# Order of the Vector engine's work in the drain steps of the cross-attention score loop, `cross_scores`

A Trainium2 kernel in raw Bass, reviewed for correctness before it was run.

## The reference

~~~python
import numpy as np
import jax
import jax.numpy as jnp
def _softmax(x, axis=-1):
    return jax.nn.softmax(x, axis=axis)
def _gelu(x):
    return jax.nn.gelu(x, approximate=True)
def _silu(x):
    return jax.nn.silu(x)
def _sigmoid(x):
    return jax.nn.sigmoid(x)
def _layernorm(x, axis=-1, eps=1e-05):
    m = jnp.mean(x, axis=axis, keepdims=True)
    v = jnp.var(x, axis=axis, keepdims=True)
    return (x - m) / jnp.sqrt(v + eps)
def _scatter_add(tgt, idx, src, axis=0):
    return tgt.at[idx].add(src)
def _segment_sum(src, seg, n):
    return jax.ops.segment_sum(src, seg, n)
kernel_name = 'mk_decoder_preln_d1_seqx_r4_b41b0b'
def setup_inputs(seed: int=0):
    np.random.seed(seed)
    _w = jnp.asarray
    def _rec_inputs():
        import jax
        import jax.numpy as jnp
        _rk = jax.random.key(seed)
        x = 7.22e-05 + 1 * jax.random.normal(jax.random.fold_in(_rk, 1), (2, 512, 512), jnp.float32)
        _lenS = 512 - jax.random.randint(jax.random.fold_in(_rk, 7), (2,), 0, max(1, 512 // 4) + 1, jnp.int32)
        _lenS2 = 1024 - jax.random.randint(jax.random.fold_in(_rk, 8), (2,), 0, max(1, 1024 // 4) + 1, jnp.int32)
        _ctx_2048P = jax.random.normal(jax.random.fold_in(_rk, 11), (2, 16, 512), jnp.float32)
        _ctx_2048c = jax.random.dirichlet(jax.random.fold_in(_rk, 511), 0.3 * jnp.ones((16,), jnp.float32), (2, 1024))
        _ctx_2048t = jnp.einsum('bsk,bkd->bsd', _ctx_2048c, _ctx_2048P)
        _ctx_2048t = _ctx_2048t * jax.lax.rsqrt(jnp.mean(jnp.square(_ctx_2048t)) + 1e-12) * 0.953939
        ctx_2048 = -0.000514642 + 1.00011 * (_ctx_2048t + 0.3 * jax.random.normal(jax.random.fold_in(_rk, 611), (2, 1024, 512), jnp.float32))
        return (x, ctx_2048)
    x, ctx_2048 = _rec_inputs()
    def _L0_attn_setup():
        import jax, jax.numpy as jnp
        import numpy as np
        B, T, HID = (1, 512, 512)
        H = 16
        D = HID // H
        EPS = 1e-05
        def _layer_norm(x, eps=1e-05):
            mu = jnp.mean(x, axis=-1, keepdims=True)
            var = jnp.mean((x - mu) ** 2, axis=-1, keepdims=True)
            return (x - mu) * jax.lax.rsqrt(var + eps)
        def _feature_map(x, gamma, beta):
            return _layer_norm(x * gamma + beta)
        key = jax.random.key(seed)
        ks = jax.random.split(key, 8)
        s = HID ** (-0.5)
        return {'hidden_states': jax.random.normal(ks[0], (B, T, HID), jnp.float32), 'Wq': jax.random.normal(ks[1], (HID, HID), jnp.float32) * s, 'Wk': jax.random.normal(ks[2], (HID, HID), jnp.float32) * s, 'Wv': jax.random.normal(ks[3], (HID, HID), jnp.float32) * s, 'Wo': jax.random.normal(ks[4], (HID, HID), jnp.float32) * s, 'gamma': 1.0 + 0.1 * jax.random.normal(ks[5], (D,), jnp.float32), 'beta': 0.1 * jax.random.normal(ks[6], (D,), jnp.float32)}
    _L0_attn_all = _L0_attn_setup()
    _L0_attn_in = {k: v for k, v in _L0_attn_all.items() if k in ('Wq', 'Wk', 'Wv', 'Wo', 'gamma', 'beta')}
    del _L0_attn_all
    def _L0_xattn_setup():
        import jax, jax.numpy as jnp
        import numpy as np
        D_MODEL = 512
        NUM_HEADS = 16
        HEAD_DIM = D_MODEL // NUM_HEADS
        def _fq_sym(x, axis):
            s = jnp.max(jnp.abs(x), axis=axis, keepdims=True) / 127.0
            s = jnp.maximum(s, 1e-08)
            q = jnp.clip(jnp.round(x / s), -127.0, 127.0) * s
            return x + jax.lax.stop_gradient(q - x)
        def _fq_unsigned(x, axis):
            s = jnp.max(x, axis=axis, keepdims=True) / 255.0
            s = jnp.maximum(s, 1e-08)
            q = jnp.clip(jnp.round(x / s), 0.0, 255.0) * s
            return x + jax.lax.stop_gradient(q - x)
        key = jax.random.key(seed)
        ks = jax.random.split(key, 8)
        B, N, M, C = (2, 512, 128, D_MODEL)
        return {'x': jax.random.normal(ks[0], (B, N, C), jnp.float32), 'cond': jax.random.normal(ks[1], (B, M, C), jnp.float32), 'Wq': jax.random.normal(ks[2], (C, C), jnp.float32) * 0.02, 'bq': jnp.zeros((C,), jnp.float32), 'Wkv': jax.random.normal(ks[3], (C, 2 * C), jnp.float32) * 0.02, 'bkv': jnp.zeros((2 * C,), jnp.float32), 'Wp': jax.random.normal(ks[4], (C, C), jnp.float32) * 0.02, 'bp': jnp.zeros((C,), jnp.float32)}
    _L0_xattn_all = _L0_xattn_setup()
    _L0_xattn_in = {k: v for k, v in _L0_xattn_all.items() if k in ('Wq', 'bq', 'Wkv', 'bkv', 'Wp', 'bp')}
    del _L0_xattn_all
    def _L0_ffn_setup():
        import jax, jax.numpy as jnp
        import numpy as np
        E = 8
        K = 2
        C = 512
        I = 352
        IS = I * 2
        B, T = (2, 512)
        key = jax.random.key(seed)
        ks = jax.random.split(key, 9)
        s = 0.02
        return {'x': jax.random.normal(ks[0], (B, T, C), dtype=jnp.float32), 'gate_w': jax.random.normal(ks[1], (E, C), dtype=jnp.float32) * s, 'w1': jax.random.normal(ks[2], (E, I, C), dtype=jnp.float32) * s, 'w2': jax.random.normal(ks[3], (E, I, C), dtype=jnp.float32) * s, 'w3': jax.random.normal(ks[4], (E, C, I), dtype=jnp.float32) * s, 'sw1': jax.random.normal(ks[5], (IS, C), dtype=jnp.float32) * s, 'sw2': jax.random.normal(ks[6], (IS, C), dtype=jnp.float32) * s, 'sw3': jax.random.normal(ks[7], (C, IS), dtype=jnp.float32) * s}
    _L0_ffn_all = _L0_ffn_setup()
    _L0_ffn_in = {k: v for k, v in _L0_ffn_all.items() if k in ('gate_w', 'w1', 'w2', 'w3', 'sw1', 'sw2', 'sw3')}
    del _L0_ffn_all
    return {'x': x, 'ctx_2048': ctx_2048, 'L0_attn_Wq': _L0_attn_in['Wq'], 'L0_attn_Wk': _L0_attn_in['Wk'], 'L0_attn_Wv': _L0_attn_in['Wv'], 'L0_attn_Wo': _L0_attn_in['Wo'], 'L0_attn_gamma': _L0_attn_in['gamma'], 'L0_attn_beta': _L0_attn_in['beta'], 'L0_xattn_Wq': _L0_xattn_in['Wq'], 'L0_xattn_bq': _L0_xattn_in['bq'], 'L0_xattn_Wkv': _L0_xattn_in['Wkv'], 'L0_xattn_bkv': _L0_xattn_in['bkv'], 'L0_xattn_Wp': _L0_xattn_in['Wp'], 'L0_xattn_bp': _L0_xattn_in['bp'], 'L0_ffn_gate_w': _L0_ffn_in['gate_w'], 'L0_ffn_w1': _L0_ffn_in['w1'], 'L0_ffn_w2': _L0_ffn_in['w2'], 'L0_ffn_w3': _L0_ffn_in['w3'], 'L0_ffn_sw1': _L0_ffn_in['sw1'], 'L0_ffn_sw2': _L0_ffn_in['sw2'], 'L0_ffn_sw3': _L0_ffn_in['sw3']}
def reference(x, ctx_2048, L0_attn_Wq, L0_attn_Wk, L0_attn_Wv, L0_attn_Wo, L0_attn_gamma, L0_attn_beta, L0_xattn_Wq, L0_xattn_bq, L0_xattn_Wkv, L0_xattn_bkv, L0_xattn_Wp, L0_xattn_bp, L0_ffn_gate_w, L0_ffn_w1, L0_ffn_w2, L0_ffn_w3, L0_ffn_sw1, L0_ffn_sw2, L0_ffn_sw3):
    import jax
    import jax.numpy as jnp
    def _L0_attn_ref(hidden_states, Wq, Wk, Wv, Wo, gamma, beta):
        import jax, jax.numpy as jnp
        import numpy as np
        B, T, HID = (1, 512, 512)
        H = 16
        D = HID // H
        EPS = 1e-05
        def _layer_norm(x, eps=1e-05):
            mu = jnp.mean(x, axis=-1, keepdims=True)
            var = jnp.mean((x - mu) ** 2, axis=-1, keepdims=True)
            return (x - mu) * jax.lax.rsqrt(var + eps)
        def _feature_map(x, gamma, beta):
            return _layer_norm(x * gamma + beta)
        b, t, _ = hidden_states.shape
        q = (hidden_states @ Wq.T).reshape(b, t, H, D)
        k = (hidden_states @ Wk.T).reshape(b, t, H, D)
        v = (hidden_states @ Wv.T).reshape(b, t, H, D)
        q = _feature_map(q, gamma, beta)
        k = _feature_map(k, gamma, beta)
        q = q * D ** (-0.5)
        attn = jnp.einsum('bqhd,bkhd->bhqk', q, k) ** 2
        mask = jnp.tril(jnp.ones((t, t), dtype=bool))
        attn = jnp.where(mask, attn, 0.0)
        o = jnp.einsum('bhqk,bkhd->bqhd', attn, v)
        z = jnp.sum(attn, axis=-1)
        o = o / (jnp.swapaxes(z, 1, 2)[..., None] + EPS)
        o = o.reshape(b, t, H * D)
        return o @ Wo.T
    def _L0_xattn_ref(x, cond, Wq, bq, Wkv, bkv, Wp, bp):
        import jax, jax.numpy as jnp
        import numpy as np
        D_MODEL = 512
        NUM_HEADS = 16
        HEAD_DIM = D_MODEL // NUM_HEADS
        def _fq_sym(x, axis):
            s = jnp.max(jnp.abs(x), axis=axis, keepdims=True) / 127.0
            s = jnp.maximum(s, 1e-08)
            q = jnp.clip(jnp.round(x / s), -127.0, 127.0) * s
            return x + jax.lax.stop_gradient(q - x)
        def _fq_unsigned(x, axis):
            s = jnp.max(x, axis=axis, keepdims=True) / 255.0
            s = jnp.maximum(s, 1e-08)
            q = jnp.clip(jnp.round(x / s), 0.0, 255.0) * s
            return x + jax.lax.stop_gradient(q - x)
        B, N, C = x.shape
        H, hd = (NUM_HEADS, HEAD_DIM)
        q = (x @ Wq + bq).reshape(1, B * N, H, hd)
        kv = (cond @ Wkv + bkv).reshape(1, -1, 2, H, hd)
        k, v = (kv[:, :, 0], kv[:, :, 1])
        scale = 1.0 / np.sqrt(hd).astype(np.float32)
        q = jnp.transpose(q * scale, (0, 2, 1, 3))
        k = jnp.transpose(k, (0, 2, 1, 3))
        v = jnp.transpose(v, (0, 2, 1, 3))
        q = _fq_sym(q, axis=-1)
        k = _fq_sym(k, axis=-1)
        v = _fq_sym(v, axis=2)
        attn = jnp.einsum('bhqd,bhkd->bhqk', q, k)
        attn = jax.nn.softmax(attn.astype(jnp.float32), axis=-1)
        attn = _fq_unsigned(attn, axis=-1)
        out = jnp.einsum('bhqk,bhkd->bhqd', attn, v)
        out = jnp.transpose(out, (0, 2, 1, 3)).reshape(B, N, C)
        return out @ Wp + bp
    def _L0_ffn_ref(x, gate_w, w1, w2, w3, sw1, sw2, sw3):
        import jax, jax.numpy as jnp
        import numpy as np
        E = 8
        K = 2
        C = 512
        I = 352
        IS = I * 2
        B, T = (2, 512)
        Bq, Tq, Cq = x.shape
        xf = x.reshape(-1, Cq)
        logits = xf @ gate_w.T
        probs = jax.nn.softmax(logits.astype(jnp.float32), axis=-1)
        topk_p, topk_i = jax.lax.top_k(probs, K)
        comb = (jax.nn.one_hot(topk_i, E, dtype=jnp.float32) * topk_p[..., None]).sum(axis=1).astype(x.dtype)
        h1 = jnp.einsum('nc,eic->eni', xf, w1)
        h2 = jnp.einsum('nc,eic->eni', xf, w2)
        h = jax.nn.silu(h1) * h2
        eo = jnp.einsum('eni,eci->enc', h, w3)
        y = jnp.einsum('enc,ne->nc', eo, comb).reshape(Bq, Tq, Cq)
        sh = jax.nn.silu(xf @ sw1.T) * (xf @ sw2.T) @ sw3.T
        return y + sh.reshape(Bq, Tq, Cq)
    x = x + _L0_attn_ref(_layernorm(x, axis=-1), L0_attn_Wq, L0_attn_Wk, L0_attn_Wv, L0_attn_Wo, L0_attn_gamma, L0_attn_beta)
    x = x + _L0_xattn_ref(_layernorm(x, axis=-1), ctx_2048, L0_xattn_Wq, L0_xattn_bq, L0_xattn_Wkv, L0_xattn_bkv, L0_xattn_Wp, L0_xattn_bp)
    x = x + _L0_ffn_ref(_layernorm(x, axis=-1), L0_ffn_gate_w, L0_ffn_w1, L0_ffn_w2, L0_ffn_w3, L0_ffn_sw1, L0_ffn_sw2, L0_ffn_sw3)
    return x
_drawn_inputs = setup_inputs
def setup_inputs(seed=0):
    import zlib
    import numpy as np
    out = dict(_drawn_inputs(seed))
    spreads = {'L0_xattn_bq': (0.0, 0.8), 'L0_xattn_bkv': (0.0, 0.1), 'L0_xattn_bp': (0.0, 0.1)}
    factors = {'L0_xattn_Wq': 7.973,
     'L0_ffn_gate_w': 5.63,
     'L0_ffn_w1': 4.838,
     'L0_ffn_w2': 4.734,
     'L0_ffn_w3': 4.749,
     'L0_ffn_sw1': 4.129,
     'L0_ffn_sw2': 4.053,
     'L0_ffn_sw3': 4.039}
    for name, (base, spread) in spreads.items():
        noise = np.random.default_rng([zlib.crc32(name.encode()), seed]).standard_normal(out[name].shape)
        drawn = base * np.exp(spread * noise) if base else spread * noise
        out[name] = jnp.asarray(drawn.astype(out[name].dtype))
    for name, factor in factors.items():
        out[name] = (out[name] * factor).astype(out[name].dtype)
    return out
~~~

## The kernel before

This version deadlocked:

~~~text
DeadlockException: Deadlock detected!
simulate(): machine quiescent with 37 timeline(s) still parked — deadlock:
  core 0 I-4489: parked on SemWait { wait: SyncWait { sync_type: semaphore, id: 194, ant_name: Some("cs_moved"), wait_mode: sem_ge_imm, wait_value: Some(127), wait_reg: None }, receive_overhead_ns: 8 }
  core 0 I-4881: parked on SemWait { wait: SyncWait { sync_type: semaphore, id: 193, ant_name: Some("cs_pairs_ok"), wait_mode: sem_ge_imm, wait_value: Some(127), wait_reg: None }, receive_overhead_ns: 4 }
  core 0 I-5465: parked on SemWait { wait: SyncWait { sync_type: semaphore, id: 194, ant_name: Some("cs_moved"), wait_mode: sem_ge_imm, wait_value: Some(127), wait_reg: None }, receive_overhead_ns: 11 }
  core 0 I-6765: parked on DeviceAcquire { device: Engine { engine: PE, component: WAIT_STAGE }, role: OTHER, parts: DeviceParts { mask: 65535, mode: 0 } }
  core 0 I-6765: parked on SemWait { wait: SyncWait { sync_type: semaphore, id: 197, ant_name: Some("cs_out_read"), wait_mode: sem_ge_imm, wait_value: Some(125), wait_reg: None }, receive_overhead_ns: 29 }
  core 0 I-6766: parked on DeviceAcquire { device: Engine { engine: PE, component: WAIT_STAGE }, role: OTHER, parts: DeviceParts { mask: 65535, mode: 0 } }
  core 0 I-6767: parked on DeviceAcquire { device: Engine { engine: PE, component: WAIT_STAGE }, role: OTHER, parts: DeviceParts { mask: 65535, mode: 0 } }
[cut]
~~~

Parts that the change does not touch are left out, as marked.

~~~python
from contextlib import ExitStack
from math import log
import concourse.bass as bass
from concourse import mybir
F32 = mybir.dt.float32
F32R = mybir.dt.float32r
BF16 = mybir.dt.bfloat16
F16 = mybir.dt.float16
U8 = mybir.dt.uint8
U32 = mybir.dt.uint32
I32 = mybir.dt.int32
ALU = mybir.AluOpType
ACT = mybir.ActivationFunctionType
AX_X = mybir.AxisListType.X
ABSMAX = bass.bass_isa.ReduceOp.absmax
P = 128
B, S, C = 2, 512, 512
TOKENS = B * S
TT = TOKENS // P
H, D = 16, 32
CK = C // P
HG = C // P
GH = P // D
BT = S // P
KEYS = 2 * 1024
KT = KEYS // P
LN_EPS = 1e-05
ATT_EPS = 1e-05
MAGIC = 12582912.0
QMAX = 127.0
PMAX = 255.0
LN_PMAX = log(PMAX)
SELF_SCALED = 3
Q_FLOOR = 1e-08
def row_halves(ap, n):
    return ap.rearrange("p (n w) -> p n w", n=n)
def constants(nc, ctx):
    def sb(name, shape, dt):
        return ctx.enter_context(nc.sbuf_tensor(name, shape, dt))
# ... lines 40 to 46 left out
    made = ctx.enter_context(nc.semaphore("const_made"))
# ... lines 48 to 64 left out
Z_TURNS = [("z", 0), ("z", 1), ("z", 2), ("q", 0), ("k", 0), ("z", 3), ("q", 1), ("k", 1), ("z", 4), ("q", 2), ("k", 2),
           ("z", 5), ("q", 3), ("k", 3), ("q", 4), ("k", 4), ("z", 6), ("z", 7), ("q", 5), ("k", 5), ("q", 6), ("k", 6),
           ("q", 7), ("k", 7)]
RING = 6
PARTS = 3
def turn_of(what, n):
    return Z_TURNS.index((what, n))
def self_attention(nc, x_dram, w_dram, gamma_dram, beta_dram, ctxT_dram, raw0, raw0_in, wkv_dram, wkv_in, stage, x_res,
                   ident, mask, minus_half, slots_dram, mv_out):
    with ExitStack() as ctx:
        def sb(name, shape, dt):
            return ctx.enter_context(nc.sbuf_tensor(name, shape, dt))
        def psum(name, shape, dt):
            return ctx.enter_context(nc.psum_tensor(name, shape, dt))
        made = []
        def sem(name):
            made.append(ctx.enter_context(nc.semaphore("sa_" + name)))
# ... lines 82 to 145 left out
        masked = sem("masked")
        av_ok = sem("av_ok")
        nd_read = sem("nd_read")
        o32_ok = sem("o32_ok")
        ohi_ok = sem("ohi_ok")
        olo_ok = sem("olo_ok")
        out_ok = sem("out_ok")
        out_read = sem("out_read")
        block = ctx.enter_context(nc.Block(no_gpsimd_drain=True))
        x_tiles = x_dram.rearrange("(t p) c -> p t c", p=P)
        STEPS = HG * PARTS
# ... lines 157 to 162 left out
        ROUNDS = [slice(0, 1), slice(1, 2), slice(2, 4), slice(4, 6), slice(6, TT)]
# ... lines 164 to 170 left out
        def _(sp):
# ... lines 172 to 192 left out
            sp.dma_start(wkv_part(stage, 0), wkv[:, :, 0:C]).then_inc(wkv_in[0], 16)
            sp.wait_ge(av_ok, B * HG * BT)
            sp.dma_start(wkv_part(stage, 1), wkv[:, :, C:2 * C]).then_inc(wkv_in[1], 16)
            sp.wait_ge(slots_zero, 16)
# ... lines 197 to 233 left out
        def _(act):
# ... lines 235 to 265 left out
            def squares(n):
                for part in range(PARTS):
                    if n:
                        act.wait_ge(av_ok, (n - 1) * BT + (BT if part == PARTS - 1 else part + 1))
                    cols = slice(part * P, S) if part < PARTS - 1 else slice(0, 3 * P)
                    for j in range(GH):
# ... lines 272 to 321 left out
        def _(v_):
# ... lines 323 to 327 left out
            def statistics(r):
                tiles = ROUNDS[r]
                v_.wait_ge(x_in[r], 16)
                for t in range(tiles.start, tiles.stop):
                    link(nc.vector.bn_stats(stats[:, t % 2, :], x_res[:, t, :]))
                    link(nc.vector.bn_aggr(mv[:, t, :], stats[:, t % 2, :]))
                nc.vector.tensor_scalar(ve[:, tiles], mv[:, tiles, 1], LN_EPS, None, ALU.add).then_inc(ve_ok, 1)
            def norm(n):
                v_.wait_ge(rstd_ok, round_of(n) + 1)
# ... lines 337 to 375 left out
            def take_sums(n):
                v_.wait_ge(av_ok, BT * (n + 1))
                nc.vector.tensor_scalar(rec[:, :], den[:, :], ATT_EPS, None, ALU.add).then_inc(nd_read, 1)
                nc.vector.tensor_copy(num_sb[:, :], num[:, :]).then_inc(nd_read, 1)
            def divide(n):
# ... lines 381 to 387 left out
            def add_out(n):
                v_.wait_ge(out_ok, n + 1)
                nc.vector.tensor_tensor(x_res[:, n, :], x_res[:, n, :], out_bank(n)[:, :], ALU.add).then_inc(out_read, 1)
            statistics(0)
            norm(0)
# ... lines 393 to 454 left out
            for n in range(BT):
                add_out(n)
            v_.wait_ge(out_read, BT)
            for t in range(BT):
                link(nc.vector.bn_stats(stats[:, t % 2, :], x_res[:, t, :]))
# ... lines 460 to 466 left out
        def _(pe):
# ... lines 468 to 524 left out
            def values(step):
# ... lines 526 to 529 left out
                for kt in ((0,), (1,), (2, 3))[part]:
# ... lines 531 to 535 left out
                    for j in range(GH):
                        rows = slice(D * j, D * (j + 1))
                        ins = nc.tensor.matmul(den[rows, kt * P:S], ones[:, :], spread(kt, j),
                                               start=(kt == 0), stop=(kt == BT - 1))
                    ins.then_inc(av_ok, 1)
            def attention(b, tiles):
                first, end = b * STEPS, (b + 1) * STEPS
                pe.wait_ge(qkT_read, 2 * BT * (b + 1))
                pe.wait_ge(zlo_ok, min(TT, BT * (b + 1) + 2))
                if b:
                    pe.wait_ge(out_read, BT - 1)
                scores(first)
                scores(first + 1)
                pe.wait_ge(v_read, tiles)
                pe.wait_ge(qk_read, 2 * tiles)
                if b:
                    output(BT - 1, range(HG))
                    pe.wait_ge(out_read, BT)
                for step in range(first, end):
                    if step + 2 < end:
# ... lines 556 to 596 left out
            for n in range(BT, TT):
                output(n, [HG - 1])
            pe.wait_ge(out_read, TT)
    return [s.num for s in made]
LOOP_TILES = 4
BLOCK_TILES = 2
BLOCKS = LOOP_TILES // BLOCK_TILES
def there(n, count):
    return not isinstance(n, int) or 0 <= n < count
def at_least(n, first):
    return not isinstance(n, int) or n >= first
def wkv_part(stage, m):
    rows = KT - (m + 1) * CK
    return stage[:, rows:rows + CK, :]
def keys_values_queries(nc, ctxT_dram, raw0, raw0_in, wkv_in, wq_dram, wq_in, wq_views, bkv_dram, bq_dram, w_hi, w_lo, k_parts,
# ... lines 612 to 614 left out
    with ExitStack() as ctx:
        def sb(name, shape, dt):
            return ctx.enter_context(nc.sbuf_tensor(name, shape, dt))
        def psum(name, shape, dt):
            return ctx.enter_context(nc.psum_tensor(name, shape, dt))
        def sem(name):
            return ctx.enter_context(nc.semaphore("ck_" + name))
# ... lines 622 to 684 left out
        TURNS = KT // LOOP_TILES
        LAST = KT - LOOP_TILES
# ... lines 687 to 715 left out
        def _(pool):
# ... lines 717 to 720 left out
            def key_rests(u, n):
                pool.wait_ge(kint_ok, n + 1)
                if at_least(n, 1):
                    pool.wait_ge(rest_ok, n)
                nc.gpsimd.tensor_tensor(kq[:, :, :], kint[:, u, :, :], per_head(step[:, u, :]), ALU.mult).then_inc(kq_ok, 1)
                pool.wait_ge(hi_ok, n + 1)
                if at_least(n, 2):
                    pool.wait_ge(lo_ok, n - 1)
                nc.gpsimd.tensor_tensor(rest[:, u, :, :], kq[:, :, :], parts[:, u, :, 0, :], ALU.subtract).then_inc(rest_ok, 1)
# ... lines 730 to 756 left out
        def _(act):
            def high_context(t, n, turn):
                if t % BLOCK_TILES == 0:
                    act.wait_ge(raw_in[t // BLOCK_TILES], 16 * turn + 16)
                if at_least(n, 2):
                    act.wait_ge(v_ok, n - 1)
                nc.scalar.copy(c_hi[:, t % 2, :, :], raw_tile(t)).then_inc(chi_ok, 1)
# ... lines 764 to 831 left out
        def _(v_):
            LINKS = 4
# ... lines 834 to 837 left out
            def quantise_keys(u, n):
                links = [0]
                def link(ins):
                    links[0] += 1
                    ins.then_inc(dve, 1)
                    v_.wait_ge(dve, n * LINKS + links[0])
                if at_least(n, 1):
                    v_.wait_ge(kint_ok, n)
                v_.wait_ge(k_ok, n + 1)
                nc.vector.tensor_tensor(kf[:, :, :], heads(kb[u][:, :]), heads(bias[:, 0:C]), ALU.add).then_inc(kf_ok, 1)
                v_.wait_ge(kf_ok, n + 1)
                link(nc.vector.tensor_reduce(rstep[:, :], kf[:, :, :], AX_X, ALU.max, apply_absolute_value=True))
                if at_least(n, 2):
                    v_.wait_ge(kq_ok, n - 1)
                link(nc.vector.tensor_scalar(step[:, u, :], rstep[:, :], 1.0 / QMAX, Q_FLOOR, ALU.mult, ALU.max))
# ... lines 853 to 876 left out
            def step_of(t, n, turn):
# ... lines 878 to 895 left out
                elif isinstance(n, int) and n == LAST:
                    nc.vector.tensor_scalar(ve[:, :], mv[:, :, 1], LN_EPS, None, ALU.add).then_inc(ve_ok, 1)
                    nc.vector.tensor_scalar(nmean[:, :], mv[:, :, 0], -1.0, None, ALU.mult).then_inc(ve_ok, 1)
                if isinstance(n, int) and LAST <= n < LAST + 2:
                    ks = slice(2 * (n - LAST), 2 * (n - LAST) + 2)
# ... lines 901 to 907 left out
            def quantise_queries(c):
# ... lines 909 to 928 left out
                nc.vector.tensor_scalar(q1[:, c % 2, :, :], kf[:, :, :], MAGIC, MAGIC, ALU.add, ALU.subtract).then_inc(q1_ok, 1)
                nc.vector.tensor_scalar(q_step[:, c, :], step[:, c % 2, :], scale, None, ALU.mult)
                nc.vector.tensor_scalar(q_nstep[:, c, :], step[:, c % 2, :], -scale, None, ALU.mult)
                v_.wait_ge(q1_ok, c + 1)
                assert links[0] == LINKS
# ... lines 934 to 960 left out
        def _(pe):
            def keys(u, n):
                pe.wait_ge(clo_ok, n + 1)
                if at_least(n, 2):
                    pe.wait_ge(kf_ok, n - 1)
                for k in range(CK):
# ... lines 967 to 970 left out
            def first_keys():
                pe.wait_ge(chi_ok, 1)
                for j, (a, w) in enumerate(((c_hi, w_hi), (c_lo, w_hi), (c_hi, w_lo))):
                    if j == 1:
                        pe.wait_ge(clo_ok, 1)
                    for k in range(CK):
                        if j != 1 and k % 2 == 0:
                            pe.wait_ge((whi_ok, None, wlo_ok)[j], k // 2 + 1)
                        ins = nc.tensor.matmul(kb[0][:, :], a[:, 0, k, :], w[:, k, 0:C],
                                               start=(k == 0 and j == 0), stop=(k == CK - 1 and j == 2))
                ins.then_inc(k_ok, 1)
            def values(u, n):
                if at_least(n, 2):
                    pe.wait_ge(vf_ok, n - 1)
                else:
# ... lines 986 to 991 left out
            def turn(u, n):
                if at_least(n, 2):
                    pe.wait_ge(tr_read, n - 1)
                for h in range(H):
# ... lines 996 to 1049 left out
FRONT = 3 * 512
BACK = KEYS - FRONT
PAIR_TILES = KEYS // (2 * P)
WORDS = KEYS // 4
def cross_scores(nc, k_parts, v_raw, v_rstep, v_int, q_int, q_step, q_nstep, o_raw, z_sum, wp_dram, bp_dram, wp, ident16,
                 p_int, pairs, pT, p_step, v_step, minus_one, x_res, used_before, ff_dram, ff_raw, ff_in):
    with ExitStack() as ctx:
        def sb(name, shape, dt):
            return ctx.enter_context(nc.sbuf_tensor(name, shape, dt))
        def psum(name, shape, dt):
            return ctx.enter_context(nc.psum_tensor(name, shape, dt))
        def sem(name):
            return ctx.enter_context(nc.semaphore("cs_" + name))
# ... lines 1063 to 1073 left out
        shared = [s[:, 1024:KEYS], s[:, FRONT:KEYS + 512]]
        turned = psum("cs_turned", [P, 512], F32)
        last_turned = s_a[0][:, 0:512]
        sa_ok = sem("sa_ok")
# ... lines 1078 to 1083 left out
        pT_ok = sem("pT_ok")
        av_ok = sem("av_ok")
        out_read = sem("out_read")
        max_ok = sem("max_ok")
        v_scaled = sem("v_scaled")
# ... lines 1089 to 1101 left out
        UNITS = TT * H
        LAG = 3
        def units(engine, step):
# ... lines 1105 to 1110 left out
            step(TT - 1, H - 1, UNITS - 1)
            for n in range(UNITS, UNITS + LAG + 1):
                step(TT, n - UNITS, n)
        def exists(n):
            return not isinstance(n, int) or 0 <= n < UNITS
        w_raw, w_hi, w_lo, bias_p = wp
        HH = H // 2
# ... lines 1118 to 1126 left out
        def _(pool):
# ... lines 1128 to 1152 left out
            def unpack(n):
# ... lines 1154 to 1156 left out
                if n >= 2:
                    pool.wait_ge(av_ok, n - 1)
                for r in range(1 if n >= UNITS - 2 else 2):
                    nc.gpsimd.tensor_copy(tiles[:, r, :, :], keys[:, r, :, :]).then_inc(pT_ok, 1)
# ... lines 1161 to 1174 left out
                    nc.gpsimd.tensor_tensor(p_step[:, t, :], z_sum[:, t, :, 0], z_sum[:, t, :, 1], ALU.add).then_inc(scaled, 1)
                    pool.wait_ge(scaled, 8 * t + 1)
                nc.gpsimd.tensor_tensor(p_step[:, t, heads], p_step[:, t, heads], minus_one[:, heads], ALU.pow).then_inc(scaled, 1)
            def scale_by_heads(t):
                pool.wait_ge(scaled, 8 * t + 5)
                nc.gpsimd.tensor_scalar(p_step[:, t, :], p_step[:, t, :], Q_FLOOR, 0.0, ALU.max, ALU.add).then_inc(scaled, 1)
                pool.wait_ge(scaled, 8 * t + 6)
                pool.wait_ge(out_read, H * (t + 1))
                heads = o_raw[:, t, :].rearrange("p (h d) -> p h d", h=H)
                nc.gpsimd.tensor_tensor(heads, heads, p_step[:, t, :].unsqueeze(2).broadcast_to([P, H, D]),
                                        ALU.mult).then_inc(scaled, 1)
            def scale_by_values(t):
                pool.wait_ge(scaled, 8 * t + 7)
                nc.gpsimd.tensor_tensor(o_raw[:, t, :], o_raw[:, t, :], v_step[:, :], ALU.mult).then_inc(scaled, 1)
            steps_of(0, slice(0, HH), low_heads)
            steps_of(0, slice(HH, H), high_heads)
            for h in range(SELF_SCALED):
                quantise_values(h)
            for n in range(UNITS):
                t, h = n // H, n % H
                if SELF_SCALED <= n + 3 < H:
                    quantise_values(n + 3)
                if t and h == 0:
                    next_high(t)
                if t and 1 <= h <= 4:
                    invert_sums(t - 1, h - 1)
                if t and h == 6:
                    scale_by_heads(t - 1)
                if t and h == 7:
                    scale_by_values(t - 1)
                if h == 9 and t + 1 < TT:
                    next_low(t + 1)
                if t in (1, 2) and 10 <= h < 14:
                    k = 2 * t - 2 + (h - 10) // 2
                    if h % 2:
                        weight_rests(k)
                    else:
                        split_weights(k)
                if t in (3, 4) and 10 <= h < 14:
                    add_bias(4 * t - 12 + h - 10)
                unpack(n)
            for s in used_before:
                nc.gpsimd.sem_clear(range(s, s + 1))
            pool.wait_ge(scaled, 8 * (TT - 1))
            pool.wait_ge(xb_ok, TT)
            pool.wait_ge(wlo_ok, CK)
            pool.wait_ge(ea_ok, UNITS)
            sums_of(TT - 1, slice(0, H), sums_kept)
            pool.wait_ge(sums_kept, 1)
        @block.scalar
        def _(act):
            def step(t, h, n):
                u = h % 2
                if exists(n):
                    if h == 0:
                        act.wait_ge(low_heads, 3 * t + 2)
                    if h == HH:
                        act.wait_ge(high_heads, 3 * t + 2)
                    act.wait_ge(bias_ok, n + 1)
                    if at_least(n, 2):
                        act.wait_ge(pairs_ok, n - 1)
                    nc.scalar.activation(p_int[:, u, FRONT:KEYS], s_b, ACT.Exp, bias=bias[:, u:u + 1],
                                         scale=step_now[:, h:h + 1], accum_out=z_now[:, h, 1:2]).then_inc(eb_ok, 1)
                    nc.scalar.activation(p_int[:, u, 0:FRONT], s_a[u], ACT.Exp, bias=bias[:, u:u + 1],
                                         scale=step_now[:, h:h + 1], accum_out=z_now[:, h, 0:1]).then_inc(ea_ok, 1)
                if at_least(n, 1) and exists(n - 1):
                    act.wait_ge(pairs_ok, n)
                    if at_least(n, 3):
                        act.wait_ge(pT_ok, 2 * n - 4)
                    source = last_turned if isinstance(n, int) and n == UNITS else turned[:, :]
                    nc.scalar.copy(pairs[:, 1 - u, :], source.bitcast(I32)).then_inc(moved, 1)
            nc.scalar.activation(table[:, :], ident16[:, 0:1], ACT.Exp)
            units(act, step)
        @block.vector
        def _(v_):
            def step(t, h, n):
                u = h % 2
                if exists(n):
                    v_.wait_ge(sa_ok, n + 1)
                    nc.vector.tensor_reduce(top[:, u, 0:1], own[u], AX_X, ALU.max).then_inc(max_ok, 1)
                if isinstance(n, int) and n in (UNITS, UNITS + 1):
                    last = n - 2
                    keys = pairs[:, last % 2, :].bitcast(U8).rearrange("p (b q two) -> p two b q", b=PAIR_TILES, two=2)
                    tiles = pT[:, last % 2, :, :].rearrange("p (b two) q -> p two b q", two=2)
                    v_.wait_ge(moved, last + 1)
                    v_.wait_ge(av_ok, last - 1)
                    nc.vector.tensor_copy(tiles[:, 1, :, :], keys[:, 1, :, :]).then_inc(pT_ok, 1)
                if at_least(n, LAG + 1) and exists(n - LAG - 1):
                    head = (h - LAG - 1) % H
                    tile = t if h > LAG else t - 1
                    v_.wait_ge(av_ok, n - LAG)
                    nc.vector.tensor_scalar(o_raw[:, tile, head * D:(head + 1) * D], turned[:, 0:D], 1.0, None,
                                            ALU.mult).then_inc(out_read, 1)
                if exists(n):
                    if h == 0:
                        v_.wait_ge(low_heads, 3 * t + 2)
                    if h == HH:
                        v_.wait_ge(high_heads, 3 * t + 2)
                    v_.wait_ge(sb_ok, n + 1)
                    nc.vector.tensor_reduce(top[:, u, 1:2], shared[u], AX_X, ALU.max).then_inc(max_ok, 1)
                    v_.wait_ge(max_ok, 2 * n + 2)
                    nc.vector.tensor_reduce(top1[:, u:u + 1], top[:, u, :], AX_X, ALU.max).then_inc(top_ok, 1)
                    v_.wait_ge(top_ok, n + 1)
                    if at_least(n, 2):
                        v_.wait_ge(ea_ok, n - 1)
                    nc.vector.tensor_scalar(bias[:, u:u + 1], top1[:, u:u + 1], nstep_now[:, h:h + 1], LN_PMAX,
                                            ALU.mult, ALU.add).then_inc(bias_ok, 1)
                if isinstance(n, int) and n + SELF_SCALED < H:
                    cols = slice((n + SELF_SCALED) * D, (n + SELF_SCALED + 1) * D)
                    nc.vector.tensor_tensor(v_raw[:, :, cols], v_raw[:, :, cols],
                                            v_rstep[:, cols].unsqueeze(1).broadcast_to([P, KT, D]),
                                            ALU.mult).then_inc(v_scaled, 1)
            units(v_, step)
        @block.tensor
        def _(pe):
            def scores_a(t, h, u):
                for i, c in enumerate(((0, 1, 2), (1, 2, 0))[u]):
                    ins = nc.tensor.matmul(s_a[u][:, c * 512:(c + 1) * 512], q_int[0:3 * D, t, h, :],
                                           k_parts[0:3 * D, h, c * 512:(c + 1) * 512], start=True, stop=True)
                    if i == 1:
                        ins.then_inc(sa_ok, 1)
            def scores_b(t, h):
                nc.tensor.matmul(s_b, q_int[0:3 * D, t, h, :], k_parts[0:3 * D, h, FRONT:KEYS], start=True,
                                 stop=True).then_inc(sb_ok, 1)
            def values(t, h, n):
                head = (h - LAG) % H
                pe.wait_ge(moved, n - 1 if exists(n - 2) else UNITS)
                if not exists(n - 1):
                    pe.wait_ge(out_read, n - LAG)
                if isinstance(t, int) and t == 0:
                    for _ in range(4):
                        nc.tensor.matmul(turned[:, 0:P], ident16[:, :], ident16[:, :], start=True, stop=True)
                pe.wait_ge(pT_ok, 2 * (n - LAG) + 2)
                if isinstance(t, int) and (t == 0 or t == 1 and h < LAG) or head >= H - LAG:
                    pe.wait_ge(v_done, head + 1)
                for k in range(KT):
                    ins = nc.tensor.matmul(turned[:, 0:D], pT[:, (h - LAG) % 2, k, :],
                                           v_int[:, k, head * D:(head + 1) * D], start=(k == 0), stop=(k == KT - 1))
                ins.then_inc(av_ok, 1)
            def transposes(u):
                for k in range(PAIR_TILES):
                    ins = nc.tensor.transpose(turned[:, k * (P // 2):(k + 1) * (P // 2)].bitcast(F16),
                                              p_int[:, u, 2 * k * P:2 * (k + 1) * P].bitcast(F16), ident16[:, :])
                ins.then_inc(pairs_ok, 1)
            def last_transposes(u):
                for k in range(PAIR_TILES):
                    ins = nc.tensor.transpose(last_turned[:, k * (P // 2):(k + 1) * (P // 2)].bitcast(F16),
                                              p_int[:, u, 2 * k * P:2 * (k + 1) * P].bitcast(F16), ident16[:, :])
                ins.then_inc(pairs_ok, 1)
            def step(t, h, n):
                u = h % 2
                following = exists(n + 1)
                next_t, next_h = t + (h + 1) // H, (h + 1) % H
                if at_least(n, 1) and exists(n - 1):
                    pe.wait_ge(ea_ok, n)
                if following:
                    scores_a(next_t, next_h, 1 - u)
                if isinstance(n, int) and n == UNITS:
                    last_transposes(1 - u)
                if at_least(n, LAG) and exists(n - LAG):
                    values(t, h, n)
                if following:
                    pe.wait_ge(eb_ok, n + 1)
                    scores_b(next_t, next_h)
                if at_least(n, 1) and exists(n - 1) and not (isinstance(n, int) and n == UNITS):
                    if at_least(n, 2):
                        pe.wait_ge(moved, n - 1)
                    if at_least(n, LAG):
                        pe.wait_ge(out_read, n - LAG + 1)
                    transposes(1 - u)
            scores_a(0, 0, 0)
            scores_b(0, 0)
            units(pe, step)
def cross_attention(nc, wq, bq, ctxT, raw0, raw0_in, wkv_in, bkv, wp, bp, v_raw, x_res, mv, rstd, ident, minus_half,
                    minus_one, ident16, ident_bf, used, ff_dram, ff_raw, ff_in):
    with ExitStack() as ctx:
        def sb(name, shape, dt):
            return ctx.enter_context(nc.sbuf_tensor(name, shape, dt))
        k_parts = sb("k_parts", [3 * D, H, KEYS], BF16)
        v_step = sb("v_step", [P, C], F32)
        with nc.sbuf_tensor("wq_raw", [P, CK, C], F32) as wq_raw:
            pass
        with nc.sbuf_tensor("wq_lo", [P, CK, C], F32R) as wq_lo, nc.sbuf_tensor("wq_hi", [P, CK, C], F32R) as wq_hi:
            pass
        v_int = sb("v_int", [P, KT, C], F16)
        with nc.sbuf_tensor("wkv_hi", [P, CK, 2 * C], F32R) as w_hi, nc.sbuf_tensor("wkv_lo", [P, CK, 2 * C], F32R) as w_lo:
# ... lines 1361 to 1365 left out
        wq_in = ctx.enter_context(nc.semaphore("wq_in"))
        keys_values_queries(nc, ctxT, raw0, raw0_in, wkv_in, wq, wq_in, (wq_raw, wq_hi, wq_lo), bkv, bq, w_hi, w_lo, k_parts, v_raw, v_step,
                            v_rstep, x_res, mv, rstd, q_int, q_step, q_nstep, minus_half, ident, ident_bf)
        o_raw = v_raw[:, 0:TT, :]
        w_raw = v_raw[:, TT:TT + CK, :]
        p_int = sb("cs_p_int", [P, 2, KEYS], U8)
# ... lines 1372 to 1378 left out
        p_step = sb("p_step", [P, TT, H], F32)
        cross_scores(nc, k_parts, v_raw, v_rstep, v_int, q_int, q_step, q_nstep, o_raw, z_sum, wp, bp,
                     (w_raw, w_hi, w_lo, bias), ident16, p_int, pairs, pT, p_step, v_step, minus_one, x_res, used,
                     ff_dram, ff_raw, ff_in)
        return o_raw, z_sum, p_step, v_step, w_hi, w_lo
def scale_output(nc, pool, t, chain, done, o_raw, z_sum, p_step, v_step, minus_one):
    o = o_raw[:, t, :]
    heads = o.rearrange("p (h d) -> p h d", h=H)
    nc.gpsimd.tensor_tensor(p_step[:, t, :], z_sum[:, t, :, 0], z_sum[:, t, :, 1], ALU.add).then_inc(chain, 1)
# ... lines 1388 to 1395 left out
E_N, I_W = 8, 352
SHARED_W = 2 * I_W
SHARED = -(-SHARED_W // P)
GROUP = 2
FIRST = 2 * GROUP
RAW = 3
HALF_T = TOKENS // 2
TOP = 2
RUNS = TOKENS * TOP // P + E_N - 1
UP_W = CK * 2 * I_W
DN = -(-I_W // P)
EXPERT_W = UP_W + DN * C
LATE = 1
EARLY = 2
TAIL = SHARED_W - (SHARED - 1) * P
assert 2 * TAIL == P
LAST_RUN = [min(TOKENS // P * (e + 1), RUNS - E_N + e + 1) - 1 for e in range(E_N)]
def run_rows(dram, u):
    return dram[u * P:(u + 1) * P, :]
def output_and_experts(nc, gate_dram, rank_dram, starts_dram, w_dram, experts_dram, slots_dram, y_dram, out_dram, x_res, mv,
                       rstd, ident, mask, minus_half, minus_one, late, raw_1, w_in):
    o_raw, z_sum, p_step, v_step, wp_hi, wp_lo = late
    with ExitStack() as ctx:
        def sb(name, shape, dt):
            return ctx.enter_context(nc.sbuf_tensor(name, shape, dt))
        def psum(name, shape, dt):
            return ctx.enter_context(nc.psum_tensor(name, shape, dt))
        def sem(name):
            return ctx.enter_context(nc.semaphore("ff_" + name))
        with ExitStack() as first_room:
            def first(name, shape, dt):
                return first_room.enter_context(nc.sbuf_tensor(name, shape, dt))
# ... lines 1428 to 1433 left out
            with nc.sbuf_tensor("co_o_hi", [P, 2, CK, P], F32R) as o_hi, nc.sbuf_tensor("co_o_lo", [P, 2, CK, P], F32R) as o_lo, \
                    nc.sbuf_tensor("co_stats", [P, 2, 6], F32) as stats, nc.sbuf_tensor("co_ve", [P, TT], F32) as ve:
# ... lines 1436 to 1461 left out
        with ExitStack() as last_room:
            def last(name, shape, dt):
                return last_room.enter_context(nc.sbuf_tensor(name, shape, dt))
# ... lines 1465 to 1574 left out
        HALVES = 2 * FIRST
        SUMS = TT * (FIRST // GROUP)
# ... lines 1577 to 1620 left out
        def _(act):
# ... lines 1622 to 1636 left out
            def hidden(c):
                half_hidden(c, 0)
                half_hidden(c, 1)
            def turned(u):
                act.wait_ge(zgT_ok, u + 1)
                if u >= 2:
# ... lines 1643 to 1682 left out
            for c in range(2, FIRST):
# ... lines 1684 to 1686 left out
                split_down(c)
            turned(0)
            for u in range(RUNS):
                act.wait_ge(h1_ok, HALVES + u + 1)
# ... lines 1691 to 1693 left out
                if u + 1 < RUNS:
                    turned(u + 1)
                if u >= 1:
                    result(u - 1)
# ... lines 1698 to 1705 left out
        def _(pool):
# ... lines 1707 to 1725 left out
            nc.gpsimd.memset(upto[:, 0, :], 0.0).then_inc(made_ok, 1)
            scale_output(nc, pool, TT - 1, o_ok, 0, o_raw, z_sum, p_step, v_step, minus_one)
            split_up(0)
            for t in range(TT):
# ... lines 1730 to 1739 left out
            for t in range(TT):
                for choice in range(TOP):
                    nc.gpsimd.indirect_dma_start(
                        slots_dram[:, :], bass.IndirectOffsetOnAxis(ap=slot_i[:, choice, t:t + 1], axis=0),
                        z[:, t, :], None).then_inc(scattered, 16)
            pool.wait_ge(scattered, 16 * TOP * TT)
            for u in range(RUNS):
# ... lines 1747 to 1751 left out
            for t in range(TT):
                if t >= 4:
                    pool.wait_ge(mixed_ok, t - 3)
                for choice in range(TOP):
                    nc.gpsimd.indirect_dma_start(
                        chosen[:, t % 4, choice, :], None, y_dram[:, :],
                        bass.IndirectOffsetOnAxis(ap=slot_i[:, choice, t:t + 1], axis=0)).then_inc(top_in[t % 4], 16)
        @block.vector
        def _(v_):
# ... lines 1761 to 1769 left out
            def residual(n):
# ... lines 1771 to 1776 left out
                v_.wait_ge(mv_ok, n + 1)
                nc.vector.tensor_scalar(ve[:, n:n + 1], mv[:, n, 1:2], LN_EPS, None, ALU.add).then_inc(ve_ok, 1)
            def low_z(t):
                v_.wait_ge(zhi_ok, t + 1)
# ... lines 1781 to 1808 left out
            def slots():
# ... lines 1810 to 1815 left out
                link(nc.vector.tensor_tensor(ends[1][:, 4:], ends[0][:, 4:], ends[0][:, 0:E_N], ALU.add))
                link(nc.vector.tensor_scalar(base[:, :], ends[1][:, 3:3 + E_N], -1.0, None, ALU.add))
                link(nc.vector.tensor_tensor(slot[:, :, :], place, base[:, :].unsqueeze(1).broadcast_to([P, TT, E_N]),
                                             ALU.add))
# ... lines 1820 to 1826 left out
                link(nc.vector.tensor_reduce(run_f[:, :], before_run[:, :, :], AX_X, ALU.add))
                nc.vector.tensor_scalar(run_expert[:, :], run_f[:, :], float(E_N - 1), None, ALU.min).then_inc(run_ok, 1)
            def hidden(c, b):
                n = hidden_number(c, b)
# ... lines 1831 to 1869 left out
            def add_y(group):
                for t in range(TT):
                    v_.wait_ge(y_ok, TT * group + t + 1)
                    nc.vector.tensor_tensor(x_res[:, t, :], x_res[:, t, :], py[t % 2][:, :], ALU.add).then_inc(y_read, 1)
            def turned(u):
                v_.wait_ge(gT_ok, u + 1)
                if u >= 2:
# ... lines 1877 to 1913 left out
            for u in range(RUNS):
# ... lines 1915 to 1918 left out
                nc.vector.tensor_tensor(run_g[:, u % 2, :], run_s[:, u % 2, :], h2[u % 2][:, 0:I_W],
                                        ALU.mult).then_inc(g_ok, 1)
                turned(u)
                if u - 1 > LAST_RUN[2] and u - LAST_RUN[2] - 2 < GROUP:
                    c = FIRST + u - LAST_RUN[2] - 2
# ... lines 1924 to 1940 left out
        def _(pe):
            def turn_o(n):
# ... lines 1943 to 1946 left out
                for k in range(CK):
                    ins = nc.tensor.transpose(to[n % 2][:, k * P:(k + 1) * P], o_raw[:, n, k * P:(k + 1) * P], ident[:, :])
                ins.then_inc(oT_ok, 1)
            def project(n):
# ... lines 1951 to 2002 left out
            def down(group):
# ... lines 2004 to 2010 left out
                for t in range(TT):
                    if group or t >= 2:
                        pe.wait_ge(y_read, TT * group + t - 1)
                    for q in range(GROUP):
                        c = GROUP * group + q
                        tile = slice(t * P, (t + 1) * P)
                        for i, (hh, w) in enumerate(((h_hi, dn_hi), (h_lo, dn_hi), (h_hi, dn_lo))):
                            ins = nc.tensor.matmul(py[t % 2][:, :], hh(c)[:, tile], w(c),
                                                   start=(q == 0 and i == 0), stop=(q == GROUP - 1 and i == 2))
                    ins.then_inc(y_ok, 1)
            def down_part(c, t):
                tile = slice(t * P, (t + 1) * P)
                if rows_of(c) == P:
                    pairs = ((h_hi, dn_hi), (h_lo, dn_hi), (h_hi, dn_lo))
                else:
                    pairs = ((h_hi, dn_hi), (h_hi, dn_lo))
                for i, (hh, w) in enumerate(pairs):
                    ins = nc.tensor.matmul(sums[t][:, :], hh(c)[:, tile], w(c),
                                           start=(c == FIRST and i == 0), stop=(c == SHARED - 1 and i == 1))
                return ins
# ... lines 2031 to 2122 left out
def decoder_layer(nc, x, ctxT, wq, wk, wv, wo, gamma, beta, cwq, cbq, cwkv, cbkv, cwp, cbp,
                  gate, rank, starts, weights, experts, out):
    with ExitStack() as ctx:
        x_res, (ident, mask, minus_half, minus_one, ident16, ident_bf) = constants(nc, ctx)
        slots_dram = nc.dram_tensor("slots", (RUNS * P, C), F32).ap()
        y_dram = nc.dram_tensor("run_y", (RUNS * P, C), F32).ap()
        mv = ctx.enter_context(nc.sbuf_tensor("mv", [P, TT, 2], F32))
        rstd = ctx.enter_context(nc.sbuf_tensor("rstd", [P, TT], F32))
        wkv_in = [ctx.enter_context(nc.semaphore(f"wkv_in{m}")) for m in range(2)]
        raw0_in = ctx.enter_context(nc.semaphore("raw0_in"))
        ff_in = [ctx.enter_context(nc.semaphore(f"ff_w_in{i}")) for i in range(RAW)]
        with nc.sbuf_tensor("ff_first_experts", [P, LATE, EXPERT_W], F32), \
                nc.sbuf_tensor("ff_raw_1", [P, RAW, 3 * C], F32) as ff_raw:
            pass
        with nc.sbuf_tensor("stage", [P, KT, C], F32) as stage, \
                nc.sbuf_tensor("ck_raw0", [P, CK, BLOCK_TILES * P], F32) as raw0:
# ... lines 2139 to 2144 left out
def _arrays(inputs):
# ... lines 2146 to 2148 left out
    a = {
# ... lines 2150 to 2152 left out
        "gamma": np.tile(f("L0_attn_gamma"), H)[None], "beta": np.tile(f("L0_attn_beta"), H)[None],
        "cwq": f("L0_xattn_Wq"), "cbq": f("L0_xattn_bq")[None],
        "cwkv": f("L0_xattn_Wkv"), "cbkv": f("L0_xattn_bkv")[None],
        "cwp": f("L0_xattn_Wp"), "cbp": f("L0_xattn_bp")[None],
        "gate": f("L0_ffn_gate_w").T,
        "rank": np.tile(np.arange(E_N, 0, -1, dtype=np.float32), TT)[None],
        "starts": P * np.arange(RUNS, dtype=np.float32)[None],
    }
    pad = np.zeros((SHARED * P - SHARED_W, C), np.float32)
# ... lines 2162 to 2166 left out
    both = np.concatenate([w[:, :, 0:TAIL] for w in last], axis=2).reshape(P, C)
    up = [np.concatenate([u[0:SHARED - 1], w[None]]) for u, w in zip(up, (both, np.zeros_like(both)))]
    down = chunks(f("L0_ffn_sw3").T)
    down[SHARED - 1, TAIL:P] = down[SHARED - 1, 0:TAIL]
# ... lines 2171 to 2177 left out
def kernel(**inputs):
# ... lines 2179 to 2183 left out
    for name, a in _arrays(inputs).items():
        arrays[f"in_{name}_dram"] = a
        args.append(nc.dram_tensor(f"in_{name}_dram", a.shape, mybir.dt.from_np(a.dtype), kind="ExternalInput").ap())
    args.append(nc.dram_tensor("out_dram", (TOKENS, C), F32, kind="ExternalOutput").ap())
# ... lines 2188 to 2191 left out
~~~

## The change

For the last two of the 128 (tile, head) units, unpacking the transposed probabilities is shared: GpSimd converts the even key tiles and the Vector engine the odd ones, which shortens the tail. The previous order made the Vector engine wait for `moved` before it had read the attention output that the TensorEngine needed released. This version evacuates that output from `turned` first and then does its half of the unpack. The rest of the pipeline is unchanged.

~~~diff
--- before.py
+++ after.py
@@ -1251,21 +1251,21 @@
                 u = h % 2
                 if exists(n):
                     v_.wait_ge(sa_ok, n + 1)
                     nc.vector.tensor_reduce(top[:, u, 0:1], own[u], AX_X, ALU.max).then_inc(max_ok, 1)
+                if at_least(n, LAG + 1) and exists(n - LAG - 1):
+                    head = (h - LAG - 1) % H
+                    tile = t if h > LAG else t - 1
+                    v_.wait_ge(av_ok, n - LAG)
+                    nc.vector.tensor_scalar(o_raw[:, tile, head * D:(head + 1) * D], turned[:, 0:D], 1.0, None,
+                                            ALU.mult).then_inc(out_read, 1)
                 if isinstance(n, int) and n in (UNITS, UNITS + 1):
                     last = n - 2
                     keys = pairs[:, last % 2, :].bitcast(U8).rearrange("p (b q two) -> p two b q", b=PAIR_TILES, two=2)
                     tiles = pT[:, last % 2, :, :].rearrange("p (b two) q -> p two b q", two=2)
                     v_.wait_ge(moved, last + 1)
                     v_.wait_ge(av_ok, last - 1)
                     nc.vector.tensor_copy(tiles[:, 1, :, :], keys[:, 1, :, :]).then_inc(pT_ok, 1)
-                if at_least(n, LAG + 1) and exists(n - LAG - 1):
-                    head = (h - LAG - 1) % H
-                    tile = t if h > LAG else t - 1
-                    v_.wait_ge(av_ok, n - LAG)
-                    nc.vector.tensor_scalar(o_raw[:, tile, head * D:(head + 1) * D], turned[:, 0:D], 1.0, None,
-                                            ALU.mult).then_inc(out_read, 1)
                 if exists(n):
                     if h == 0:
                         v_.wait_ge(low_heads, 3 * t + 2)
                     if h == HH:
~~~

## The check

The check is the build for the chip, then a run in the instruction-level simulator with its race detector on. The run must end, and the outputs must be finite and agree with the reference within bounds. The ways it can end:

A. it passes
B. a data race: two accesses to the same memory (SBUF, PSUM or DRAM) that nothing orders, a PSUM bank conflict among them
C. a semaphore race: a wait that different increments can meet, or an increment or clear that is not ordered with a wait and can change what the wait sees
D. deadlock or hang: instructions wait on each other for ever, whether the build finds the cycle, the simulator stops, or the run times out
E. NaN or inf turns up in an output or on the way
F. wrong values: finite, but they differ from the reference by more than the check allows
G. a read of memory that was never written or still holds another tile's data, or an access out of bounds
H. the build refuses the kernel: no space, an operand or instruction that the hardware rules do not allow, or a check of the builder such as low-precision accumulation
I. the chip stops the program with an error

## The review, before the run

Constants: `UNITS` = 128 and `LAG` = 3, so the drain steps are n = 128 to 131.

**The old cycle.** PE step 127 waits `out_read` >= 125 before it transposes unit 126. The 125th increment is the Vector read of unit 124 in Vector step 128. That read used to stand behind `v_.wait_ge(moved, last + 1)`, which is 127 and needs those transposes. In the new order the read waits only for `av_ok` >= 125, given by PE step 127's `values`, so the cycle is gone.

**Rest of the drain, for liveness.**
- PE 128 does `last_transposes` (`pairs_ok` 128), then values of unit 125 (`moved` 127, `pT_ok` 252), giving `av_ok` 126.
- Vector 129 reads unit 125 (`out_read` 126), then copies unit 127 after `moved` 128.
- PE 129 needs `moved` 128, `out_read` 126 and `pT_ok` 254. PE 130 needs `out_read` 127 and `pT_ok` 256.
- The total of `pT_ok` is 126·2 + 2 + 2 = 256. Every wait can be reached.

**PSUM `turned` and `last_turned`.** Values of unit 125 overwrite unit 126's transposes after `moved` >= 127. Units 126 and 127 wait for `out_read` 126 and 127. `last_turned` is in `s_a[0]`, whose last scores (unit 126) were consumed before `ea_ok` 128. Safe.

**Indices.** At n = 128, head = (0−4) % 16 = 12 and tile = 7, which is unit 124. The copy uses slot 126 % 2 = 0, and `values` at h = 1 reads slot (1−3) % 2 = 0. The 2048 bytes split as 8·128·2. All correct.

**Slot reuse in `pT`.** The Vector copy of unit 126 overwrites unit 124's tiles after `av_ok` >= 125, and that of unit 127 after `av_ok` >= 126. Safe.

**`pT_ok`, the place that deserves the least trust.** GpSimd increments it in `unpack`. The Vector engine now increments it too, through `nc.vector.tensor_copy(tiles[:, 1, :, :], keys[:, 1, :, :]).then_inc(pT_ok, 1)`. All waits are cumulative counts that assume one ordered stream of increments.

- Before its copy of unit 126 the Vector engine has waited for `moved` >= 127 and `av_ok` >= 125.
- ACT step 127, which gives `moved` 127, waited only for `pT_ok` >= 2·127−4 = 250. PE's values of unit 124 likewise waited for 250.
- So nothing orders GpSimd's two copies of unit 125 (increments 251 and 252) before the Vector copy of unit 126.
- PE step 128 waits `pT_ok` >= 2·125+2 = 252 before reading unit 125's tiles. One GpSimd copy of unit 125 plus the Vector copy of unit 126 also make 252, with unit 125's odd tiles unwritten.
- ACT step 128 waits for the same 252 before it overwrites `pairs[:, 1, :]`, which GpSimd may still be reading for unit 125.

The next wait has the same fault. PE step 129 waits for 254. `out_read` >= 126 puts the Vector copy of unit 126 before it, by Vector program order. The remaining increment can then be GpSimd's unit 126 copy or the Vector copy of unit 127, which waits only for `moved` 128 and `av_ok` 126. Only the final wait for 256 is unambiguous, since it needs every increment.

In the likely timing GpSimd finishes unit 125 before `moved` reaches 127, so values would probably come out right. That is timing, not ordering, and a detector of semaphore races should object. The old version never reached a Vector increment of `pT_ok`, so its deadlock hid this. A second semaphore for the Vector half, waited on separately, would close it.

**Numerics and build rules.** The moved statements are the same instructions as before, and the build already accepted them.

Chances: A 12%, B 9%, C 71%, D 3%, E 1%, F 2%, G 1%, H 1%, I 0%.

Forecast: C

## The result

The version failed with a semaphore race.

~~~text
SemaphoreRace: DVE (I-5468) increments semaphore 195:cs_pT_ok from 253 to 254 and is not ordered after PE (I-6784)'s wait for it >= 252, which can be met by Pool (I-4486) (incremented it to 251), Pool (I-4487) (incremented it to 252) and also by Pool (I-4486) (incremented it to 251) and this update: on hardware the wait may pass after either.
~~~

## The repair

A later version passed the same check. Against the failing version:

~~~diff
--- before.py
+++ after.py
@@ -1076,18 +1076,19 @@
         last_turned = s_a[0][:, 0:512]
         sa_ok = sem("sa_ok")
         sb_ok = sem("sb_ok")
         bias_ok = sem("bias_ok")
         ea_ok = sem("ea_ok")
         eb_ok = sem("eb_ok")
         pairs_ok = sem("pairs_ok")
         moved = sem("moved")
         pT_ok = sem("pT_ok")
+        pT_late = sem("pT_late")
         av_ok = sem("av_ok")
         out_read = sem("out_read")
         max_ok = sem("max_ok")
         v_scaled = sem("v_scaled")
         v_own = sem("v_own")
         v_shifted = sem("v_shifted")
         v_done = sem("v_done")
         top_ok = sem("top_ok")
         low_heads = sem("low_heads")
@@ -1258,19 +1259,19 @@
                     v_.wait_ge(av_ok, n - LAG)
                     nc.vector.tensor_scalar(o_raw[:, tile, head * D:(head + 1) * D], turned[:, 0:D], 1.0, None,
                                             ALU.mult).then_inc(out_read, 1)
                 if isinstance(n, int) and n in (UNITS, UNITS + 1):
                     last = n - 2
                     keys = pairs[:, last % 2, :].bitcast(U8).rearrange("p (b q two) -> p two b q", b=PAIR_TILES, two=2)
                     tiles = pT[:, last % 2, :, :].rearrange("p (b two) q -> p two b q", two=2)
                     v_.wait_ge(moved, last + 1)
                     v_.wait_ge(av_ok, last - 1)
-                    nc.vector.tensor_copy(tiles[:, 1, :, :], keys[:, 1, :, :]).then_inc(pT_ok, 1)
+                    nc.vector.tensor_copy(tiles[:, 1, :, :], keys[:, 1, :, :]).then_inc(pT_late, 1)
                 if exists(n):
                     if h == 0:
                         v_.wait_ge(low_heads, 3 * t + 2)
                     if h == HH:
                         v_.wait_ge(high_heads, 3 * t + 2)
                     v_.wait_ge(sb_ok, n + 1)
                     nc.vector.tensor_reduce(top[:, u, 1:2], shared[u], AX_X, ALU.max).then_inc(max_ok, 1)
                     v_.wait_ge(max_ok, 2 * n + 2)
                     nc.vector.tensor_reduce(top1[:, u:u + 1], top[:, u, :], AX_X, ALU.max).then_inc(top_ok, 1)
@@ -1298,19 +1299,23 @@
                                  stop=True).then_inc(sb_ok, 1)
             def values(t, h, n):
                 head = (h - LAG) % H
                 pe.wait_ge(moved, n - 1 if exists(n - 2) else UNITS)
                 if not exists(n - 1):
                     pe.wait_ge(out_read, n - LAG)
                 if isinstance(t, int) and t == 0:
                     for _ in range(4):
                         nc.tensor.matmul(turned[:, 0:P], ident16[:, :], ident16[:, :], start=True, stop=True)
-                pe.wait_ge(pT_ok, 2 * (n - LAG) + 2)
+                if isinstance(n, int) and n - LAG >= UNITS - 2:
+                    pe.wait_ge(pT_ok, 2 * (UNITS - 2) + n - LAG - UNITS + 3)
+                    pe.wait_ge(pT_late, n - LAG - UNITS + 3)
+                else:
+                    pe.wait_ge(pT_ok, 2 * (n - LAG) + 2)
                 if isinstance(t, int) and (t == 0 or t == 1 and h < LAG) or head >= H - LAG:
                     pe.wait_ge(v_done, head + 1)
                 for k in range(KT):
                     ins = nc.tensor.matmul(turned[:, 0:D], pT[:, (h - LAG) % 2, k, :],
                                            v_int[:, k, head * D:(head + 1) * D], start=(k == 0), stop=(k == KT - 1))
                 ins.then_inc(av_ok, 1)
             def transposes(u):
                 for k in range(PAIR_TILES):
                     ins = nc.tensor.transpose(turned[:, k * (P // 2):(k + 1) * (P // 2)].bitcast(F16),
~~~

## Which parts matter

Each of these was run through the same check:

- only the part of the repair at lines 1085 to 1085 (from `av_ok = sem("av_ok")`) of the failing version: failed with a semaphore race, as before
- the repair without its part at lines 1267 to 1267 (from `nc.vector.tensor_copy(tiles[:, 1, :, :], keys[:, 1, :, :]).then_inc(pT`) of the failing version: failed with a semaphore race, as before
- the repair without its part at lines 1307 to 1307 (from `pe.wait_ge(pT_ok, 2 * (n - LAG) + 2)`) of the failing version: deadlocked ("DeadlockException: Deadlock detected! / simulate(): machine quiescent with 6 timeline(s) still parked — deadlock: /   core 0 I-5477: parked on SemWait { wait: SyncWait { sync_type: semaphore, id: 197, ant_name: Some("cs_av_ok"), wait_mode: sem_ge_imm, wait_value: Some(128), wait_reg: None }, receive_overhead_ns: 7 }")

## Why

**The fault.** Two engines increment `pT_ok` in the last units, and the waits on it are running totals. GpSimd does `nc.gpsimd.tensor_copy(tiles[:, r, :, :], keys[:, r, :, :]).then_inc(pT_ok, 1)`, two copies per unit and one for units 126 and 127. The Vector engine adds the missing half with `nc.vector.tensor_copy(tiles[:, 1, :, :], keys[:, 1, :, :]).then_inc(pT_ok, 1)`.

**The arithmetic.**
- GpSimd's units 0 to 125 give 252 increments, so unit 125's two copies are numbers 251 and 252. The tool calls them Pool I-4486 and I-4487.
- The TensorEngine's `pe.wait_ge(pT_ok, 2 * (n - LAG) + 2)` equals 252 at n = 128, just before it reads unit 125's tiles.
- The Vector copy of unit 126 stands behind `v_.wait_ge(moved, last + 1)`, which is 127, and `v_.wait_ge(av_ok, last - 1)`, which is 125.
- The producers of those two counts had waited only for `pT_ok` >= 250: the ScalarEngine at n = 127 (2·127−4) and `values` of unit 124 (2·124+2).

Nothing therefore puts increments 251 and 252 before the Vector increment. The wait for 252 can be met by both GpSimd copies, or by I-4486 and the Vector copy, which is what the message says.

**Which Vector copy.** The Vector copy of unit 127 comes after the Vector read that needs `av_ok` >= 126. That count is produced by the matmuls behind the wait for 252, so this copy is ordered after the wait. The update in the message is therefore unit 126's copy. Its step from 253 to 254 means that GpSimd's copy of unit 126 had already landed in this run. The order here was harmless; the code did not enforce it.

**Relation to the change.** In the earlier version the `moved` wait stood before the Vector read of unit 124, and the run stopped with waits for `moved` 127 and `out_read` 125 parked. The Vector increment was never reached. The reordering removed that cycle and let the run reach a fault already in the code. The passing version keeps the reordering.

**The repair.**
- `pT_late = sem("pT_late")` only supplies a second semaphore. With that line alone the race stays.
- `.then_inc(pT_late, 1)` on the Vector copy takes the second engine off `pT_ok`. Without it the race stays. After it, 252 can be reached only by GpSimd's own sequence.
- The split wait in `values` follows from that. Unit 126 now needs `pT_ok` 253 and `pT_late` 1, and unit 127 needs 254 and 2. Without it the kernel deadlocks. GpSimd's total is now 126·2 + 2 = 254, so the old wait for 256 at n = 130 can never be met. The parked wait for `av_ok` >= 128 fits the Vector read at n = 131, behind that TensorEngine wait.

This is a cure. Each of the two semaphores now has one incrementing engine, in its program order, and the reader waits for both halves. In the run without the split wait, 254 at n = 129 is met by GpSimd's units 126 and 127 alone, so `pT_ok` no longer covers the Vector half of unit 126. That half is then ordered only indirectly: the TensorEngine also waits for `out_read` >= 126, and the Vector read that gives it stands after the copy of unit 126 in Vector program order. The run shows that the new wait is needed for liveness; no run shows that it is needed for data ordering, but it states the dependency directly.

**Not settled.** The tool named only the wait for 252. The ScalarEngine's wait for 252 at n = 128 and the old TensorEngine wait for 254 look ambiguous by the same count, but no run isolates them. In the repaired code the ScalarEngine's wait can be met by GpSimd's increments alone, and the TensorEngine's wait at n = 129 is replaced by `pT_ok` 253 and `pT_late` 1. Part of `unpack` is left out above.

## On a chip

It could do harm: if GpSimd's second copy of unit 125 finished after the Vector copy of unit 126, the wait for 252 could pass early and the matmuls could read a half of unit 125's `pT` slot not yet rewritten, giving wrong values with no error. This rests on the code and on the Trainium skill's "Trainium Architecture — The Big Picture", which says the engines run in parallel and are ordered only by semaphores. Whether chip timing ever produces that order is not run; in the simulated run GpSimd was ahead.

## The review in hindsight

The forecast was right. The deciding step was to ask what the Vector copy of unit 126 had already waited for, instead of stopping when the totals balanced: "So nothing orders GpSimd's two copies of unit 125 (increments 251 and 252) before the Vector copy of unit 126." It followed the waits on `moved` and `av_ok` back to their producers, found both at 250, and named the wait for 252 that the tool reported.

Its remark that GpSimd would likely be ahead fits the message, in which the counter already stood at 253. It also kept its walk through the drain for liveness apart from the question of which increments can end a wait.

One thing is thin. The suggested fix, "A second semaphore for the Vector half, waited on separately", does not say that the `pT_ok` thresholds have to be recomputed; in the repair 254 and 256 become 253 and 254. The run without that part of the repair deadlocked, so the thresholds are not a detail.

## What to carry to other kernels

When work is split between two engines, look at every semaphore both now increment: a wait on a running total can be ended by the wrong increments unless each increment beyond that total is ordered after the increments the wait is meant to count, or after the wait itself. Totals that add up show that enough increments exist; they do not show that those increments are reached (the version before this one had the same totals and deadlocked), nor which increments end a wait. When one engine's increments move to a new semaphore, recompute every threshold on the old one, since a wait that still counts the moved increments can hang, and check that each reader of the moved work is still ordered after it. A version that stops in a deadlock says nothing about the code behind the stuck wait.
